# A change to a kernel

A Trainium2 kernel in raw Bass. Each change is traced through the code before it is run; then its result is given, and at the end why.

## The inputs

From the reference program:

~~~python
kernel_name = 'mk_adj_resnorm_d2_adj_256_7b468e'
~~~

The reference program's inputs, by name, type and shape:

~~~text
x: float32 [16, 1024, 256]
adj: float32 [1024, 1024]
L0_gnn_para: float32 [1, 256, 32, 32]
L0_gnn_kv_w: float32 [256, 512]
L1_gnn_W1: float32 [512, 256]
L1_gnn_b1: float32 [512]
L1_gnn_g1: float32 [512]
L1_gnn_be1: float32 [512]
L1_gnn_W2: float32 [256, 512]
L1_gnn_b2: float32 [256]
L1_gnn_g2: float32 [256]
L1_gnn_be2: float32 [256]
~~~

## The kernel

This version passes the check below. Parts that the changes do not touch are left out, as marked.

~~~python
import concourse.bass as bass
from concourse import mybir
from contextlib import ExitStack
import itertools
F32 = mybir.dt.float32
F32R = mybir.dt.float32r
ALU = mybir.AluOpType
ACT = mybir.ActivationFunctionType
AX = mybir.AxisListType
P = 128
BANK = 512
HEADS = 4
EPS = 1e-5
def wait(eng, sem, count):
    if isinstance(count, int) and count <= 0:
        return
    eng.wait_ge(sem, count)
# ... lines 18 to 24 left out
def row_moments(nc, dve, stats, part, mean, veps, n, part_done, veps_done, base, sign=1.0):
# ... lines 26 to 30 left out
    nc.vector.tensor_scalar(mean, part[:, 0, :], 0.5 * sign, None, ALU.mult).then_inc(part_done, 1)
    nc.vector.tensor_tensor(part[:, 1, :], part[:, 1, :], part[:, 1, :], ALU.mult).then_inc(part_done, 1)
    wait(dve, part_done, base + 5)
    nc.vector.scalar_tensor_tensor(part[:, 2, :], part[:, 2, :], 4.0 / n, part[:, 1, :], ALU.mult, ALU.add)\
        .then_inc(part_done, 1)
    wait(dve, part_done, base + 6)
    nc.vector.tensor_scalar(veps, part[:, 2, :], 0.25, EPS, ALU.mult, ALU.add).then_inc(veps_done, 1)
def attention_layer(nc, x, adj, para, kv_w, sums, x1):
    B, N, C = x.shape
    T = N // P
    CT = C // P
    HD = C // HEADS
    NH = N // BANK
    SCALE = (1.0 + 1e-6) / (HD ** 0.5 + 1e-6)
    WR, DR, AR, PR = 3, 3, 2, 4
    PAIRS = T // 2
    SG = P // 4
    SN = N // 4
    SQ = SN // P
    MAX_HALVES = [[[0, 2, 1], [2, 1, 1, 1, 0], [2, 1, 1, 1, 1], [1, 1, 0, 0, 0]]] + \
# ... lines 51 to 56 stand in the diff
    adj_v = adj.rearrange("(p t) m -> t p m", t=T)
    sums_v = sums.rearrange("(p t) -> p t", t=T)
    sums_row = sums.rearrange("(o n) -> o n", o=1).broadcast_to([P, N])
    para_v = para.rearrange("o (c p) h w -> p (o c) (h w)", p=P)
    kvw_v = kv_w.rearrange("(c p) n -> p c n", p=P)
    with ExitStack() as ctx:
        def sb(name, shape, dt=F32):
            return ctx.enter_context(nc.sbuf_tensor(name, shape, dt))
        def pb(name, shape):
            return ctx.enter_context(nc.psum_tensor(name, shape, F32))
        def sem(name):
            return ctx.enter_context(nc.semaphore(name))
        ident = sb("ident", [P, P])
        neg_para = sb("neg_para", [P, CT, N])
        kvw_hi = sb("kvw_hi", [P, CT, 2 * C], F32R)
        kvw_lo = sb("kvw_lo", [P, CT, 2 * C], F32R)
        adj_ring = sb("adj_ring", [P, AR, N])
        scr = sb("scr", [P, DR, N])
        w_hi = sb("w_hi", [P, WR, N], F32R)
        w_lo = sb("w_lo", [P, WR, N], F32R)
        x32 = sb("x32", [P, T, C])
        x_hi = sb("x_hi", [P, T, C], F32R)
        x_lo = sb("x_lo", [P, T, C], F32R)
        xT_hi = sb("xT_hi", [P, CT, N], F32R)
        xT_lo = sb("xT_lo", [P, CT, N], F32R)
        cb = sb("cb", [P, N])
        csum = sb("csum", [P, T])
        ka = [sb(f"ka{h}", [P, N], F32R) for h in range(HEADS)]
        kb = [sb(f"kb{h}", [P, N], F32R) for h in range(2)]
        qa = [sb(f"qa{h}", [P, N], F32R) for h in range(HEADS)]
        qb = [sb(f"qb{h}", [P, N], F32R) for h in range(HEADS)]
        v = sb("v", [P, T, C])
        probs = sb("probs", [P, PR, N])
        psum = sb("psum", [P, 2, N])
        ones = sb("ones_a", [P, SG])
        rden = sb("rden", [P, 2, T])
        res = sb("res", [P, T, C])
        heads_t = sb("heads_t", [P, 2, BANK])
        mxs = sb("mxs", [P, T])
        mx2 = sb("mx2", [P, NH, T])
        stats = sb("stats", [P, T, 6])
        neg_mean = sb("neg_mean", [P, T])
        part = sb("part", [P, 3, T])
        veps = sb("veps", [P, T])
        rstd = sb("rstd", [P, T])
        shift = sb("shift", [P, T])
        neg_half = sb("neg_half", [P, T])
        sc_ps = pb("sc_ps", [P, 2, N])
        pv_ps = pb("pv_ps", [P, 2, BANK])
        mx_ps = pb("mx_ps", [P, 2, BANK])
        def own(h):
            return slice(HD * (h % 2), HD * (h % 2) + HD)
# ... lines 109 to 119 stand in the diff
        qa_in = [sem(f"qa_in{h}") for h in range(HEADS)]
        kb_in = [sem(f"kb_in{h}") for h in range(2)]
        block = ctx.enter_context(nc.Block())
        @block.sync
        def _(sp):
            def load_adj(b, n):
                wait(sp, s["w_done"], 8 * b + n - 1)
                sp.dma_start(adj_ring[:, n % AR, :], adj_v[n]).then_inc(adj_in[n % AR], 16)
            def load_x(b):
                wait(sp, s["xt_ready"], 2 * b)
                wait(sp, s["x_split"], b)
                sp.dma_start(x32[:, :, :], x_v[b]).then_inc(s["x_in"], 16)
            def spread_sums(b):
                wait(sp, s["xhi_done"], T * (b + 1))
                sp.dma_start(sums_v, csum[:, :]).then_inc(s["sums_out"], 16)
                wait(sp, s["sums_out"], 16 * (b + 1))
                wait(sp, s["abs_done"], 8 * b)
                sp.dma_start(cb[:, :], sums_row).then_inc(s["cb_in"], 16)
            def copy_kb(b, h):
                wait(sp, s["kh_done"], 4 * b + h + 1)
                if h > 1:
                    wait(sp, s["row_done"], 4 * b + h)
                elif h == 0:
                    wait(sp, s["row_done"], 4 * b)
                sp.dma_start(kb[h % 2][own(h), :].bitcast(F32), ka[h][own(h), :].bitcast(F32))\
                    .then_inc(kb_in[h % 2], 16)
            def copy_qa(b, h):
                wait(sp, s["qh_done"], 4 * b + h + 1)
                sp.dma_start(qa[h][other(h), :].bitcast(F32), qa[h][own(h), :].bitcast(F32)).then_inc(qa_in[h], 16)
            def store_x1(b):
                wait(sp, s["res_done"], b + 1)
                sp.dma_start(x1_v[b], res[:, :, :]).then_inc(s["x1_out"], 16)
            def body(b, last):
                load_adj(b, 4)
                if not last:
                    load_x(b + 1)
                for n in range(5, T):
                    load_adj(b, n)
                copy_qa(b, 1)
                copy_kb(b, 1)
                copy_qa(b, 2)
                copy_qa(b, 3)
                if not isinstance(b, int) or b > 0:
                    store_x1(b - 1)
                wait(sp, s["x1_out"], 16 * b)
                sp.dma_start(res[:, :, :], res_v[b]).then_inc(s["res_in"], 16)
                if not last:
                    load_adj(b + 1, 0)
                    load_adj(b + 1, 1)
                copy_kb(b, 2)
                if not last:
                    spread_sums(b + 1)
                copy_kb(b, 3)
                if not last:
# ... lines 174 to 180 stand in the diff
            spread_sums(0)
            sp.dma_start(neg_para[:, :, :], para_v).then_inc(s["para_in"], 16)
            load_adj(0, 2)
            load_adj(0, 3)
            sp.wait_ge(s["kq_set"], 2 * HEADS)
            copy_kb(0, 0)
            over_batches(sp, B, body)
            store_x1(B - 1)
            wait(sp, s["x1_out"], 16 * B)
        @block.gpsimd
        def _(pool):
            pool.memset(ident[:, :], 0.0).then_inc(s["ident_set"], 1)
            pool.wait_ge(s["ident_set"], 1)
            pool.affine_select(out=ident[:, :], in_=ident[:, :], compare_op=ALU.not_equal, fill=1.0, base=0,
                               pattern=[[-1, P]], channel_multiplier=1).then_inc(s["ident_set"], 1)
            pool.memset(neg_half[:, :], -0.5).then_inc(s["ident_set"], 1)
            pool.wait_ge(s["ident_set"], 3)
            for k in range(2 + HEADS):
                if k:
                    pool.wait_ge(s["kq_set"], k)
                operand, h = (kb[k], k) if k < 2 else (qb[k - 2], k - 2)
                pool.memset(operand[other(h), :].bitcast(F32), 0.0).then_inc(s["kq_set"], 1)
            for h in range(2):
                pool.wait_ge(s["kq_set"], 2 + HEADS + h)
                one = other(h).start
                pool.memset(kb[h][one:one + T, :].bitcast(F32), 1.0).then_inc(s["kq_set"], 1)
            pool.wait_ge(s["kq_set"], 2 * HEADS)
            def rsqrt(b):
                wait(pool, s["veps_done"], b + 1)
# ... lines 210 to 212 left out
                pool.tensor_tensor(shift[:, :], neg_mean[:, :], rstd[:, :], ALU.mult).then_inc(s["rstd_done"], 1)
            def split_x(b):
                wait(pool, s["ql_done"], 4 * b)
                wait(pool, s["xhi_done"], T * (b + 1))
                pool.tensor_tensor(x_lo[:, :, :], x32[:, :, :], x_hi[:, :, :].bitcast(F32), ALU.subtract)\
                    .then_inc(s["x_split"], 1)
            def q_low(b, h):
# ... lines 220 to 223 left out
                wait(pool, s["qr_done"], 2 * b + h // 2 + 1)
                pool.tensor_tensor(qb[h][own(h), :], scr[own(h), h // 2, :], qa[h][own(h), :].bitcast(F32),
                                   ALU.subtract).then_inc(s["ql_done"], 1)
            def body(b, last):
                if not isinstance(b, int) or b > 0:
                    rsqrt(b - 1)
                for h in range(HEADS):
                    q_low(b, h)
                if not last:
                    split_x(b + 1)
                    wait(pool, s["x_split"], b + 2)
                wait(pool, s["ql_done"], 4 * b + 4)
                for h in range(HEADS):
                    for k in range(1, POOL_ADDS + 1):
                        done = POOL_ADDS * (4 * b + h) + k - 1
                        if k == 1:
                            wait(pool, s["sum_ready"], 4 * b + h - 1)
                        else:
                            wait(pool, s["pool_added"], done)
# ... lines 243 to 250 stand in the diff
        def _(act):
            def xt_high(b, half):
                wait(act, s["xt_ready"], 2 * b + half + 1)
                nc.scalar.activation(xT_hi[:, :, half * BANK:(half + 1) * BANK], mx_ps[:, :, :], ACT.Copy)\
                    .then_inc(s["xth_done"], 1)
            def distance(b, n):
                if n == 0:
                    wait(act, s["cb_in"], 16 * (b + 1))
                    wait(act, s["ql_done"], 4 * b)
                else:
                    wait(act, s["wlo_done"], 8 * b + n - 2)
                nc.scalar.activation(scr[:, n % DR, :], cb[:, :], ACT.Abs, bias=csum[:, n:n + 1], scale=-1.0)\
                    .then_inc(s["abs_done"], 1)
            def tanh_half(b, n):
                wait(act, s["abs_done"], 8 * b + n + 1)
                d = scr[:, n % DR, :]
                nc.scalar.activation(d, d, ACT.Tanh, scale=0.5 / C).then_inc(s["tanh_done"], 1)
# ... lines 268 to 274 stand in the diff
                nc.scalar.activation(ka[h][own(h), :], src[own(h), :, :].rearrange("p a n -> p (a n)"), ACT.Copy)\
                    .then_inc(s["kh_done"], 1)
            def q_first(b):
                wait(act, s["qt_done"], 3 * b + 1)
                nc.scalar.activation(qa[0][own(0), 0:BANK], scr[own(0), 0, 0:BANK], ACT.Relu).then_inc(s["q_first"], 1)
            def q_high(b, h):
                wait(act, s["qt_done"], 3 * b + h // 2 + 2)
                cols = slice(0 if h else BANK, N)
                nc.scalar.activation(qa[h][own(h), cols], scr[own(h), h // 2, cols], ACT.Relu).then_inc(s["qh_done"], 1)
            def relu_q(b, c):
                wait(act, s["qh_done"], 4 * b + 2 * c + 2)
                if c == 0:
                    wait(act, s["q_doubled"], b + 1)
                nc.scalar.activation(scr[:, c, :], scr[:, c, :], ACT.Relu).then_inc(s["qr_done"], 1)
            def v_copy(b, j):
                wait(act, s["v_ready"], 2 * b + j + 1)
                nc.scalar.activation(v[:, 4 * j:4 * j + 4, :], mx_ps[:, :, :].rearrange("p a (m c) -> p (a m) c", m=2),
                                     ACT.Copy).then_inc(s["v_evac"], 1)
            def exponential(b, h, i):
# ... lines 294 to 300 left out
                else:
                    wait(act, s["pool_added"], POOL_ADDS * (4 * b + h) + max(1, i - PR))
                nc.scalar.activation(probs[:, i % PR, :], sc_ps[:, t % 2, :], ACT.Exp, scale=SCALE)\
                    .then_inc(s["exp_done"], 1)
            def head_copy(b, h):
                wait(act, s["pv_done"], 32 * b + 8 * h + 8)
                wait(act, s["back_ready"], 4 * b + h - 1)
                wait(act, s["denT_ready"], 4 * b + h)
                nc.scalar.activation(heads_t[:, h % 2, :], pv_ps[:, h % 2, :], ACT.Copy).then_inc(s["copied_out"], 1)
            def den_copy(b, h):
                wait(act, s["sum_ready"], 4 * b + h + 1)
                wait(act, s["back_ready"], 4 * b + h)
                nc.scalar.activation(heads_t[:, (h + 1) % 2, 0:SN], pv_ps[:, h % 2, 0:SN], ACT.Copy)\
                    .then_inc(s["den_copied"], 1)
            def normalise(b, tiles=range(T)):
                wait(act, s["rstd_done"], 2 * b + 2)
                for n in tiles:
                    last = nc.scalar.activation(res[:, n, :], res[:, n, :], ACT.Identity, bias=shift[:, n:n + 1],
                                                scale=rstd[:, n:n + 1])
# ... lines 320 to 326 stand in the diff
                    nc.scalar.activation(x_hi[:, n, :], x32[:, n, :], ACT.Copy, accum_out=csum[:, n:n + 1])\
                        .then_inc(s["xhi_done"], 1)
            def prepare(b, h, p):
                if h == 2 and p:
                    distance(b, p - 1)
                    tanh_half(b, p - 1)
                if (h, p) == (3, 0):
                    xt_high(b, 0)
                    w_high(b, 0)
                if (h, p) == (3, 1):
                    xt_high(b, 1)
                    w_high(b, 1)
                if (h, p) == (3, 2):
                    w_high(b, 2)
                    distance(b, 3)
                    tanh_half(b, 3)
                    k_high(b, 0)
                    k_high(b, 1)
            def body(b, last):
                before = not isinstance(b, int) or b > 0
                if before:
# ... lines 348 to 362 stand in the diff
                w_high(b, 7)
                q_first(b)
                q_high(b, 0)
                q_high(b, 1)
                relu_q(b, 0)
                q_high(b, 2)
                q_high(b, 3)
                v_copy(b, 0)
                relu_q(b, 1)
                if not last:
                    x_high(b + 1, range(0, 3))
                k_high(b, 2)
                k_high(b, 3)
                if not last:
                    x_high(b + 1, range(3, 6))
                v_copy(b, 1)
                if not last:
                    x_high(b + 1, range(6, T))
                for h in range(HEADS):
                    for p in range(PAIRS):
                        exponential(b, h, 2 * p)
                        exponential(b, h, 2 * p + 1)
                        if before and h == 0 and p < 2:
                            normalise(b - 1, range(4 * p, 4 * p + 4))
                        if not last:
                            prepare(b + 1, h, p)
                        if h and p == 0:
# ... lines 390 to 396 stand in the diff
            distance(0, 0)
            tanh_half(0, 0)
            distance(0, 1)
            tanh_half(0, 1)
# ... lines 401 to 412 stand in the diff
            normalise(B - 1)
        @block.vector
        def _(dve):
            dve.memset(ones[:, :], 1.0).then_inc(s["consts_set"], 1)
            kvw32 = scr[:, 0, :].rearrange("p (c n) -> p c n", c=CT)
            dve.wait_ge(s["kvw_in"], 16)
            nc.vector.tensor_copy(kvw_hi[:, :, :], kvw32).then_inc(s["consts_set"], 1)
            dve.wait_ge(s["consts_set"], 2)
            nc.vector.tensor_tensor(kvw_lo[:, :, :], kvw32, kvw_hi[:, :, :].bitcast(F32), ALU.subtract)\
                .then_inc(s["consts_set"], 1)
            def xt_low(b, half):
                wait(dve, s["xth_done"], 2 * b + half + 1)
                cols = slice(half * BANK, (half + 1) * BANK)
                nc.vector.tensor_tensor(xT_lo[:, :, cols], mx_ps[:, :, :], xT_hi[:, :, cols].bitcast(F32),
                                        ALU.subtract).then_inc(s["xtl_done"], 1)
            def weigh(b, n):
                wait(dve, s["tanh_done"], 8 * b + n + 1)
                wait(dve, adj_in[n % AR], 16 * (4 * b + n // AR + 1))
                d = scr[:, n % DR, :]
# ... lines 432 to 438 stand in the diff
                wait(dve, s["kh_done"], 4 * b + h + 1)
                src = (mx_ps, pv_ps)[h // 2]
                nc.vector.tensor_tensor(ka[h][other(h), :], src[own(h), :, :].rearrange("p a n -> p (a n)"),
                                        ka[h][own(h), :].bitcast(F32), ALU.subtract).then_inc(s["kl_done"], 1)
            def q_times_para(b, c):
                if c == 0:
                    for nh in range(NH):
                        wait(dve, s["g_first"], 2 * b + nh + 1)
                        cols = slice(nh * BANK, (nh + 1) * BANK)
                        nc.vector.tensor_tensor(scr[:, 0, cols], sc_ps[:, 0, cols], neg_para[:, 0, cols], ALU.mult)\
                            .then_inc(s["qt_done"], 1)
                    return
                wait(dve, s["g_step"], 8 * b + 8)
                nc.vector.tensor_tensor(scr[:, c, :], sc_ps[:, c, :], neg_para[:, c, :], ALU.mult)\
                    .then_inc(s["qt_done"], 1)
            def double_q(b):
                wait(dve, s["qt_done"], 3 * b + 2)
                nc.vector.tensor_scalar(qa[0][other(0), :], scr[own(0), 0, :], 0.0, None, ALU.max)\
                    .then_inc(s["q_doubled"], 1)
            def maxima(b, h, tiles):
                for n in tiles:
# ... lines 460 to 469 left out
                if h and T - 1 in tiles:
# ... lines 471 to 473 left out
            def maxima_row(b, h):
# ... lines 475 to 478 left out
                nc.vector.scalar_tensor_tensor(qb[h][r:r + T, :].rearrange("t (u p) -> t u p", p=P),
                                               src.broadcast_to([T, T, P]), -1.0, diagonal.broadcast_to([T, T, P]),
                                               ALU.mult, ALU.mult)\
# ... lines 482 to 492 left out
            def add_head(b, h):
                wait(dve, s["back_ready"], 4 * b + h + 1)
                wait(dve, s["rden_done"], 4 * b + h + 1)
                if h == 0:
                    wait(dve, s["res_in"], 16 * (b + 1))
                for n in range(T):
                    out = res[:, n, h * HD:(h + 1) * HD]
                    col = (n % 4) * P + (n // 4) * HD
                    last = nc.vector.scalar_tensor_tensor(out, pv_ps[:, h % 2, col:col + HD],
                                                          rden[:, h % 2, n:n + 1], out, ALU.mult, ALU.add)
# ... lines 503 to 507 left out
            def moments(b):
                wait(dve, s["stats_done"], T * (b + 1))
                row_moments(nc, dve, stats, part, neg_mean[:, :], veps[:, :], C, s["mv_done"], s["veps_done"], 6 * b,
                            sign=-1.0)
            def body(b, last):
                before = not isinstance(b, int) or b > 0
                if before:
                    add_last(b - 1, HEADS - 1)
                weigh(b, 4)
                w_low(b, 3)
                weigh(b, 5)
                w_low(b, 4)
                if before:
                    invert_sums(b - 1, HEADS - 1)
                weigh(b, 6)
                w_low(b, 5)
                if before:
                    add_head(b - 1, HEADS - 1)
                weigh(b, 7)
                w_low(b, 6)
# ... lines 528 to 535 stand in the diff
                maxima(b, 0, range(T))
                maxima_row(b, 0)
                k_low(b, 2)
                k_low(b, 3)
                maxima(b, 1, range(T))
                maxima_row(b, 1)
                for h in (1, 2):
                    maxima(b, h + 1, range(0, 1))
                    add_last(b, h - 1)
                    maxima(b, h + 1, range(1, 4))
                    maxima(b, h + 1, range(4, 7))
                    invert_sums(b, h - 1)
                    maxima(b, h + 1, range(7, T))
                    maxima_row(b, h + 1)
                    add_head(b, h - 1)
                    if h == 2 and not last:
                        weigh(b + 1, 0)
                add_last(b, 2)
                if not last:
                    weigh(b + 1, 1)
                    xt_low(b + 1, 0)
                    w_low(b + 1, 0)
                    xt_low(b + 1, 1)
                    weigh(b + 1, 2)
                    w_low(b + 1, 1)
                invert_sums(b, 2)
                if not last:
                    w_low(b + 1, 2)
                    weigh(b + 1, 3)
                    k_low(b + 1, 0)
                    k_low(b + 1, 1)
                add_head(b, 2)
# ... lines 568 to 585 stand in the diff
            add_head(B - 1, HEADS - 1)
            row_stats(B - 1)
            moments(B - 1)
        @block.tensor
        def _(pe):
            def product(out, terms):
                for k, (lhsT, rhs) in enumerate(terms):
                    ins = nc.tensor.matmul(out, lhsT, rhs, start=k == 0, stop=k == len(terms) - 1)
                return ins
            def split_terms(pairs):
                out = []
                for (a_hi, a_lo), (b_hi, b_lo) in pairs:
# ... lines 598 to 604 stand in the diff
                    for q in range(4):
                        ins = nc.tensor.transpose(mx_ps[:, c, q * P:(q + 1) * P],
                                                  x32[:, 4 * half + q, c * P:(c + 1) * P], ident[:, :])
                ins.then_inc(s["xt_ready"], 1)
            def k_terms(c, nh):
                ws = slice(c * P, (c + 1) * P)
                cols = slice(nh * BANK, (nh + 1) * BANK)
                return split_terms([((kvw_hi[:, k, ws], kvw_lo[:, k, ws]), (xT_hi[:, k, cols], xT_lo[:, k, cols]))
                                    for k in range(CT)])
            def k_product(b):
                wait(pe, s["xtl_done"], 2 * b + 2)
                wait(pe, s["row_done"], 4 * b)
                for nh in range(NH):
                    ins = product(mx_ps[:, nh, :], k_terms(0, nh))
                ins.then_inc(s["k_ready"], 1)
            def k_piece(b, nh, piece):
                if nh == 0 and piece == 0:
                    wait(pe, s["res_added"], 4 * b)
                terms = k_terms(1, nh)
                for k in range(3 * piece, 3 * piece + 3):
# ... lines 625 to 628 left out
            def v_product(b, j, tiles=range(4), part=(0, 6)):
                if j == 0:
                    wait(pe, s["kl_done"], 4 * b + 2)
                else:
                    wait(pe, s["v_evac"], 2 * b + 1)
                for m in tiles:
                    rows = slice((4 * j + m) * P, (4 * j + m + 1) * P)
                    terms = split_terms([((xT_hi[:, k, rows], xT_lo[:, k, rows]),
                                          (kvw_hi[:, k, C:2 * C], kvw_lo[:, k, C:2 * C])) for k in range(CT)])
# ... lines 638 to 642 left out
            def g_product(b):
                before = not isinstance(b, int) or b > 0
                wait(pe, s["exp_done"], 32 * b)
                wait(pe, s["x_split"], b + 1)
                for n in range(T):
                    wait(pe, s["wlo_done"], 8 * b + n + 1)
                    for c in range(CT):
                        ch = slice(c * P, (c + 1) * P)
                        for nh in range(NH):
                            cols = slice(nh * BANK, (nh + 1) * BANK)
                            terms = split_terms([((x_hi[:, n, ch], x_lo[:, n, ch]),
                                                  (w_hi[:, n % WR, cols], w_lo[:, n % WR, cols]))])
# ... lines 655 to 659 left out
                    ins.then_inc(s["g_step"], 1)
                    if before and n == 1:
                        sum_up(b - 1, HEADS - 1)
                    if before and n == 2:
                        transpose_sums(b - 1, HEADS - 1)
                    if before and n == 3:
                        transpose_back(b - 1, HEADS - 1)
            def max_scores(b, h, n, halves=range(NH)):
                if h == 0:
                    if n == 0:
                        wait(pe, s["q_first"], b + 1)
                        wait(pe, s["q_doubled"], b + 1)
                        wait(pe, s["kl_done"], 4 * b + 1)
                    if n * P == BANK:
                        wait(pe, s["qh_done"], 4 * b + 1)
                    if n < 2:
                        wait(pe, s["qt_done"], 3 * b + n + 2)
                    else:
                        wait(pe, s["max_done"], 64 * b + 2 * (n - 1))
                elif n == 0 and 0 in halves:
                    wait(pe, s["row_done"], 4 * b + h)
                    wait(pe, qa_in[h], 16 * (b + 1))
                    wait(pe, s["kl_done"], 4 * b + h + 1)
# ... lines 683 to 697 left out
            def scores(b, h, i, parts=(0, 1), halves=range(NH)):
                t = 8 * h + i
                if 0 in parts and 0 in halves:
                    wait(pe, s["exp_done"], 32 * b + t - 1)
                    if t < 2:
                        wait(pe, s["qt_done"], 3 * b + t + 2)
                    if t == 1:
                        wait(pe, s["row_done"], 4 * b + 1)
                    if i == 0 and h:
                        wait(pe, qa_in[h], 16 * (b + 1))
                        wait(pe, s["kl_done"], 4 * b + h + 1)
# ... lines 709 to 721 left out
            def values(b, h, i):
                t = 8 * h + i
                wait(pe, s["exp_done"], 32 * b + t + 1)
                if i == 0 and h < 2:
                    wait(pe, s["v_evac"], 2 * b + 2)
                    wait(pe, s["kl_done"], 4 * b + 4)
# ... lines 728 to 760 left out
            def body(b, last):
# ... lines 762 to 775 left out
                for h in range(HEADS):
                    more = h + 1 < HEADS
# ... lines 778 to 808 left out
                values(b, HEADS - 1, T - 2)
                values(b, HEADS - 1, T - 1)
            pe.wait_ge(s["ident_set"], 3)
            transpose_x(0, 0)
            transpose_x(0, 1)
            pe.wait_ge(s["consts_set"], 3)
            k_product(0)
            pe.wait_ge(s["kq_set"], 2 * HEADS)
            over_batches(pe, B, body)
            sum_up(B - 1, HEADS - 1)
            transpose_sums(B - 1, HEADS - 1)
            transpose_back(B - 1, HEADS - 1)
def aggregate_layer(nc, x1, adj, w1, b1, g1, be1, w2, ident, pre, w2_hi, w2_lo, scale1, shift1, pre1):
    B, N, C = x1.shape
    H = w1.shape[0]
    T, CT, HT, NH = N // P, C // P, H // P, N // BANK
# ... lines 825 to 830 left out
    with ExitStack() as ctx:
# ... lines 832 to 844 left out
        w1_hi = sb("w1_hi", [P, CT, H], F32R)
        w1_lo = sb("w1_lo", [P, CT, H], F32R)
# ... lines 847 to 849 left out
        agg_hi = sb("agg_hi", [P, CT, N], F32R)
        agg_lo = sb("agg_lo", [P, CT, N], F32R)
# ... lines 852 to 868 left out
        ag_ps = pb("ag_ps", [P, NH, CT, BANK])
        pre_ps = pb("pre_ps", [P, HT, BANK])
        s = {n: sem("b_" + n) for n in (
            "w1_in", "w2_in", "w2_ready", "w2h_done", "w2l_done", "vec_in", "consts_set", "aug_done", "diag_done", "rowsum_done", "colsum_done", "deg_done",
# ... lines 873 to 881 left out
        def _(sp):
# ... lines 883 to 903 left out
            sp.wait_ge(s["w1_ready"], CT)
# ... lines 905 to 910 left out
        def _(pool):
            pool.memset(ident[:, :], 0.0).then_inc(s["consts_set"], 1)
            pool.memset(ones[:, :], 1.0).then_inc(s["consts_set"], 1)
            pool.memset(neg_half[:, :], -0.5).then_inc(s["consts_set"], 1)
            pool.wait_ge(s["consts_set"], 3)
            pool.affine_select(out=ident[:, :], in_=ident[:, :], compare_op=ALU.not_equal, fill=1.0, base=0,
                               pattern=[[-1, P]], channel_multiplier=1).then_inc(s["consts_set"], 1)
            pool.wait_ge(s["consts_set"], 4)
            for t in range(T):
# ... lines 920 to 923 left out
                pool.tensor_tensor(block_diag[:, t, :], blk, ident[:, :], ALU.mult).then_inc(s["diag_done"], 1)
# ... lines 925 to 933 left out
        def _(act):
            for t in range(T):
# ... lines 936 to 938 left out
                nc.scalar.activation(junk[:, :], adjs[:, t, :], ACT.Copy, accum_out=rowsum[:, t:t + 1])\
                    .then_inc(s["rowsum_done"], 1)
                act.wait_ge(s["at_ready"], t + 1)
                nc.scalar.activation(at32[:, :, t * P:(t + 1) * P],
                                     ag_ps[:, t % 2, :, :].rearrange("p c (m n) -> p (c m) n", n=P), ACT.Copy)\
                    .then_inc(s["atc_done"], 1)
                if t == 0:
                    for c in range(CT):
                        act.wait_ge(s["w1_ready"], c + 1)
                        nc.scalar.activation(w1_hi[:, c, :], pre_ps[:, c, :], ACT.Copy).then_inc(s["w1h_done"], 1)
            for m in range(T):
                act.wait_ge(s["at_scaled"], m + 1)
                nc.scalar.activation(a_hi[:, m, :], at32[:, m, :], ACT.Copy).then_inc(s["ath_done"], 1)
            act.wait_ge(s["w2_ready"], 1)
            nc.scalar.activation(w2_hi[:, :, :].rearrange("p t o -> p (t o)"),
                                 pre_ps[:, 0:2, :].rearrange("p a n -> p (a n)"), ACT.Copy).then_inc(s["w2h_done"], 1)
            act.wait_ge(s["vec_in"], 48)
            def pair(g, last):
                for e in range(2):
                    b = 2 * g + e
                    for j in range(NH):
                        wait(act, s["ag_ready"], 2 * b + j + 1)
                        nc.scalar.activation(agg_hi[:, :, j * BANK:(j + 1) * BANK], ag_ps[:, j, :, :], ACT.Copy)\
# ... lines 962 to 971 left out
        def _(dve):
# ... lines 973 to 979 left out
            for t in range(T):
# ... lines 981 to 983 left out
                if t == 0:
                    for c in range(CT):
# ... lines 986 to 1000 left out
            for t in range(T):
                nc.vector.tensor_scalar(block_diag[:, t, :], ident[:, :], dinv[:, t:t + 1], None, ALU.mult)\
# ... lines 1003 to 1009 left out
            for m in range(T):
                nc.vector.scalar_tensor_tensor(at32[:, m, :], at32[:, m, :], dinv[:, m:m + 1],
                                               pre_ps[:, 2:4, :].rearrange("p c n -> p (c n)"), ALU.mult, ALU.mult)\
# ... lines 1013 to 1044 left out
            nc.vector.tensor_tensor(scale1[:, :], g1s[:, :], rstd[:, :], ALU.mult).then_inc(s["scale_done"], 1)
            dve.wait_ge(s["scale_done"], 1)
            nc.vector.tensor_tensor(shift1[:, :], mv[:, :, 0], scale1[:, :], ALU.mult).then_inc(s["shift_done"], 1)
# ... lines 1048 to 1050 left out
        def _(pe):
            pe.wait_ge(s["consts_set"], 4)
            for t in range(T):
# ... lines 1054 to 1060 left out
                if t == 0:
                    pe.wait_ge(s["w1_in"], 16)
                    for c in range(CT):
# ... lines 1064 to 1073 left out
            pe.wait_ge(s["w1l_done"], CT)
# ... lines 1075 to 1081 left out
            def first_aggregate():
                for m in range(T):
                    pe.wait_ge(s["atl_odd" if m % 2 else "atl_even"], m // 2 + 1)
                    for j in range(NH):
                        cols = slice(j * BANK, (j + 1) * BANK)
                        for c in range(CT):
# ... lines 1088 to 1093 left out
            def pair(g, last):
                for e in range(2):
                    b = 2 * g + e
                    wait(pe, s["x1l_done"], b + 1)
                    first = isinstance(b, int) and b == 0
                    if first:
                        first_aggregate()
                    for j in () if first else range(NH):
                        wait(pe, s["agl_done"], 2 * b + j - 1)
                        cols = slice(j * BANK, (j + 1) * BANK)
                        for c in range(CT):
# ... lines 1105 to 1113 left out
                    for j in range(NH):
                        wait(pe, s["agl_done"], 2 * b + j + 1)
                        cols = slice(j * BANK, (j + 1) * BANK)
                        for t in range(HT):
                            wait(pe, s["pre_done"], 8 * b + 4 * j + t - 3)
                            for c in range(CT):
                                hid = slice(t * P, (t + 1) * P)
                                terms = [(w1_hi, agg_hi), (w1_lo, agg_hi), (w1_hi, agg_lo)]
                                for k, (l, r) in enumerate(terms):
                                    ins = nc.tensor.matmul(pre_ps[:, t, :], l[:, c, hid], r[:, c, cols],
                                                           start=c == 0 and k == 0, stop=c == CT - 1 and k == 2)
                            ins.then_inc(s["pre_ready"], 1)
            over_batches(pe, B // 2, pair)
def stored(b, n):
    return b + n - 2 if isinstance(b, int) and b < 2 else b - 2
def output_layer(nc, pre1, x1, b2, g2, be2, hid, w2_hi, w2_lo, scale1, shift1, scale2, shift2, pre2, y, x1_in):
    B, H, N = pre1.shape
    O = w2_hi.shape[2]
    HT, OT, NH = H // P, O // P, N // BANK
# ... lines 1133 to 1135 left out
    with ExitStack() as ctx:
# ... lines 1137 to 1151 left out
        s = {n: sem("c_" + n) for n in (
            "vec_in", "consts_set", "relu_done", "hh_done", "hl_done",
# ... lines 1154 to 1175 left out
        def _(pool):
            pool.memset(neg_half[:, :], -0.5).then_inc(s["consts_set"], 1)
            pool.wait_ge(s["consts_set"], 1)
# ... lines 1179 to 1203 left out
        def _(dve):
            def split(b, e, j):
                cols = slice(j * BANK, (j + 1) * BANK)
                if isinstance(b, int) and (b, j) == (0, 0):
# ... lines 1208 to 1221 left out
            def pair(g, last):
                for e in range(2):
                    b = 2 * g + e
                    for j in range(NH):
# ... lines 1226 to 1229 left out
                        if not isinstance(b, int) or b or j:
# ... lines 1231 to 1247 left out
            nc.vector.tensor_tensor(scale2[:, :], g2s[:, :], rstd[:, :], ALU.mult).then_inc(s["scale_done"], 1)
            dve.wait_ge(s["scale_done"], 1)
            nc.vector.tensor_tensor(shift2[:, :], mv[:, :, 0], scale2[:, :], ALU.mult).then_inc(s["shift_done"], 1)
# ... lines 1251 to 1253 left out
        def _(pe):
            def pair(g, last):
                for e in range(2):
                    b = 2 * g + e
                    for j in range(NH):
                        first = isinstance(b, int) and (b, j) == (0, 0)
# ... lines 1260 to 1276 left out
def final_layer(nc, x1, pre2, ident, scale2, shift2, y, x1_in, out):
    B, N, C = x1.shape
    T, CT, NH = N // P, C // P, N // BANK
# ... lines 1280 to 1284 left out
    x1_v = x1.rearrange("b (p o t) c -> b p o t c", o=CT, t=T // CT)
    out_v = out.rearrange("b (p o t) c -> b p o t c", o=CT, t=T // CT)
    with ExitStack() as ctx:
# ... lines 1288 to 1292 left out
        z = sb("z", [P, 2, CT, N])
# ... lines 1294 to 1302 left out
        s = {n: sem("d_" + n) for n in (
            "consts_set", "z_done", "zT_ready", "added", "stats_done", "moment_step", "rstd_done", "shift_done",
            "part_done", "veps_done", "y_act", "y_dve", "y_out")}
        y_in = list(x1_in) + [sem(f"d_y_in{b}") for b in range(R, 12)]
        def rows(b):
            if b < R:
                return y[:, b, :, :].rearrange("p (o t) c -> p o t c", o=CT)
            if b < R + R2:
                return y2[:, b - R, :, :].rearrange("p (o t) c -> p o t c", o=CT)
            k = NH * (b - R - R2)
            return pre2[:, :, k:k + NH, :].rearrange("p o j n -> p o (j n)").rearrange("p o (t c) -> p o t c", c=C)
        def row_tile(b, n):
            return rows(b)[:, n // (T // CT), n % (T // CT), :]
# ... lines 1316 to 1319 left out
        def _(sp):
            def load(b):
                wait(sp, s["z_done"], CT * (b - R - R2 + 1))
# ... lines 1323 to 1341 left out
        def _(pool):
            pool.memset(neg_half[:, :], -0.5).then_inc(s["consts_set"], 1)
            pool.wait_ge(s["consts_set"], 1)
            def moments(b):
# ... lines 1346 to 1355 left out
                pool.tensor_scalar(neg_mean[:, :], part[:, 0, :], -0.5, None, ALU.mult).then_inc(step, 1)
                wait(pool, step, base + 4)
                pool.tensor_tensor(part[:, 1, :], part[:, 1, :], part[:, 1, :], ALU.mult).then_inc(step, 1)
                wait(pool, step, base + 5)
                pool.tensor_scalar(part[:, 2, :], part[:, 2, :], 4.0 / C, None, ALU.mult).then_inc(step, 1)
# ... lines 1361 to 1363 left out
                pool.tensor_scalar(veps[:, :], part[:, 2, :], 0.25, EPS, ALU.mult, ALU.add).then_inc(step, 1)
                wait(pool, step, base + 8)
            for b in range(B):
# ... lines 1367 to 1375 left out
                pool.tensor_tensor(shift[:, b % 2, :], neg_mean[:, :], rstd[:, b % 2, :], ALU.mult)\
                    .then_inc(s["shift_done"], 1)
        @block.scalar
        def _(act):
# ... lines 1380 to 1385 left out
            def affine(b):
                wait(act, s["zT_ready"], b - 1)
                for c in range(CT):
# ... lines 1389 to 1400 left out
        def _(dve):
            def normalise(b):
                wait(dve, s["shift_done"], b + 1)
                for n in tiles_of(b)[1]:
                    last = nc.vector.tensor_scalar(row_tile(b, n), row_tile(b, n), rstd[:, b % 2, n:n + 1],
                                                   shift[:, b % 2, n:n + 1], ALU.mult, ALU.add)
                last.then_inc(s["y_dve"], 1)
            for b in range(B):
                wait(dve, s["zT_ready"], b + 1)
                wait(dve, y_in[b % len(y_in)], 16 * (b // len(y_in) + 1))
                nc.vector.tensor_tensor(rows(b), z_ps[:, b % 2, :, :].rearrange("p (o t) c -> p o t c", o=CT),
# ... lines 1412 to 1426 left out
        def _(pe):
            for b in range(B):
                wait(pe, s["added"], b - 1)
                for c in range(CT):
                    wait(pe, s["z_done"], CT * b + c + 1)
# ... lines 1432 to 1435 left out
def program(nc, x, adj, para, kv_w, w1, b1, g1, be1, w2, b2, g2, be2, out):
    B, N, C = x.shape
    H, O = w1.shape[0], w2.shape[0]
# ... lines 1439 to 1475 left out
~~~

## The check

Each version is built for the chip and then run in the instruction-level simulator with its race detector on. The run must end, and the outputs must be finite and agree with the reference within bounds. A version can fail by a data race, a semaphore race, a deadlock, NaN or inf, wrong values, a read of memory that it has not written, or a refusal by the build. The simulator fills memory that was never written with NaN and refuses most reads of bytes that still belong to an earlier tile. The race detector takes semaphore waits and drains, with what follows from them, as order. Queue order serves between TensorE's matmuls and transposes, except in the row-tile case below; on another engine it does not order a compute instruction's write after an earlier compute instruction's read, whatever the distance. It also counts as data races, when nothing orders them, two engines on one PSUM bank and 32-partition quadrant, reads included; two matmuls from different row tiles of one tiling mode into one bank and quadrant; and two Pool instructions in which different Q7 cores both read or both write the same 16 partitions, the cores being counted from each operand's start partition. A wait on an engine's compute instruction covers its earlier compute instructions. Most reads of SBUF or PSUM bytes last written under another tensor's name are refused, padding included.

## Change 1, to the kernel above

~~~diff
--- before.py
+++ after.py
@@ -51,6 +51,7 @@
         2 * [[[0, 1, 1, 1, 1], [1, 1, 1, 1, 0], [2, 1, 1, 1, 1], [1, 1, 0, 0, 0]]]
     SUM_PAIR, DEN_PAIR, BACK_PAIR = 1, 2, 3
     POOL_ADDS = T - 2
+    POOL_TILES = (1, 3, 5)
     x_v = x.rearrange("b (p t) c -> b p t c", t=T)
     res_v = x.rearrange("b (t p) c -> b p t c", p=P)
     x1_v = x1.rearrange("b (t p) c -> b p t c", p=P)
@@ -109,11 +110,11 @@
         def other(h):
             return slice(HD - HD * (h % 2), 2 * HD - HD * (h % 2))
         s = {n: sem(n) for n in (
-            "kvw_in", "para_in", "ident_set", "kq_set", "consts_set", "x_in", "res_in", "x1_out",
+            "kvw_in", "para_in", "ident_set", "kq_set", "consts_set", "x_first", "x_in", "res_in", "x1_out",
             "sums_out", "cb_in", "xt_ready", "k_ready", "g_step", "g_first", "v_ready", "mx_ready", "st_ready", "pv_done",
             "rowT_ready",
             "xth_done", "abs_done", "tanh_done", "whi_done", "kh_done", "qh_done", "v_evac", "exp_done",
-            "xhi_done", "x_split", "xtl_done", "w_done", "wlo_done", "kl_done", "qt_done", "q_first", "q_doubled",
+            "xhi_done", "x_split", "xtl_done", "w_done", "wlo_done", "kl_done", "whp_done", "para_ready", "qt_done", "q_first", "q_doubled",
             "ql_done", "qr_done", "max_done", "merged", "row_done", "pool_added", "acc_done", "sum_ready", "rden_done",
             "copied_out", "den_copied", "denT_ready", "back_ready", "res_added", "stats_done", "mv_done", "veps_done", "rstd_done", "res_done")}
         adj_in = [sem(f"adj_in{i}") for i in range(AR)]
@@ -174,7 +175,8 @@
                     load_adj(b + 1, 2)
                     load_adj(b + 1, 3)
                     copy_kb(b + 1, 0)
-            load_x(0)
+            sp.dma_start(x32[:, 0:4, :], x_v[0][:, 0:4, :]).then_inc(s["x_first"], 16)
+            sp.dma_start(x32[:, 4:T, :], x_v[0][:, 4:T, :]).then_inc(s["x_in"], 16)
             sp.dma_start(scr[:, 0, :].rearrange("p (c n) -> p c n", c=CT), kvw_v).then_inc(s["kvw_in"], 16)
             load_adj(0, 0)
             load_adj(0, 1)
@@ -243,8 +245,19 @@
                         wait(pool, s["exp_done"], 32 * b + 8 * h + k + 1)
                         pool.tensor_tensor(psum[:, h % 2, :], probs[:, 0, :] if k == 1 else psum[:, h % 2, :],
                                            probs[:, k % PR, :], ALU.add).then_inc(s["pool_added"], 1)
+            def w_high_first(n):
+                wait(pool, s["whp_done"], n // 2)
+                wait(pool, s["w_done"], n + 1)
+                wait(pool, s["g_step"], n - WR + 1)
+                pool.tensor_copy(w_hi[:, n % WR, :], scr[:, n % DR, :]).then_inc(s["whp_done"], 1)
             split_x(0)
             pool.wait_ge(s["x_split"], 1)
+            for n in POOL_TILES:
+                w_high_first(n)
+            pool.wait_ge(s["whp_done"], len(POOL_TILES))
+            pool.wait_ge(s["para_in"], 16)
+            pool.tensor_scalar(neg_para[:, :, :], neg_para[:, :, :], -1.0, None, ALU.mult).then_inc(s["para_ready"], 1)
+            pool.wait_ge(s["para_ready"], 1)
             over_batches(pool, B, body)
             rsqrt(B - 1)
         @block.scalar
@@ -268,7 +281,9 @@
             def w_high(b, n):
                 wait(act, s["w_done"], 8 * b + n + 1)
                 wait(act, s["g_step"], 8 * b if n < WR else 8 * b + n - WR + 1)
-                nc.scalar.activation(w_hi[:, n % WR, :], scr[:, n % DR, :], ACT.Copy).then_inc(s["whi_done"], 1)
+                skipped = isinstance(b, int) and b == 0 and n - 1 in POOL_TILES
+                nc.scalar.activation(w_hi[:, n % WR, :], scr[:, n % DR, :], ACT.Copy)\
+                    .then_inc(s["whi_done"], 2 if skipped else 1)
             def k_high(b, h):
                 wait(act, s["k_ready"], 2 * b + h // 2 + 1)
                 src = (mx_ps, pv_ps)[h // 2]
@@ -320,7 +335,10 @@
                 if T - 1 in tiles:
                     last.then_inc(s["res_done"], 1)
             def x_high(b, tiles):
-                wait(act, s["x_in"], 16 * (b + 1))
+                if isinstance(b, int) and b == 0 and T - 1 not in tiles:
+                    wait(act, s["x_first"], 16)
+                else:
+                    wait(act, s["x_in"], 16 * (b + 1))
                 wait(act, s["g_step"], 8 * b)
                 wait(act, s["sums_out"], 16 * b)
                 for n in tiles:
@@ -348,15 +366,20 @@
                     head_copy(b - 1, HEADS - 1)
                 distance(b, 4)
                 tanh_half(b, 4)
-                w_high(b, 3)
+                if before:
+                    w_high(b, 3)
                 distance(b, 5)
                 tanh_half(b, 5)
                 if before:
                     den_copy(b - 1, HEADS - 1)
                 w_high(b, 4)
+                if not before:
+                    k_high(b, 0)
+                    k_high(b, 1)
                 distance(b, 6)
                 tanh_half(b, 6)
-                w_high(b, 5)
+                if before:
+                    w_high(b, 5)
                 distance(b, 7)
                 tanh_half(b, 7)
                 w_high(b, 6)
@@ -390,7 +413,8 @@
                             head_copy(b, h - 1)
                         if h and p == SUM_PAIR:
                             den_copy(b, h - 1)
-            x_high(0, range(T))
+            x_high(0, range(4))
+            x_high(0, range(4, T))
             xt_high(0, 0)
             xt_high(0, 1)
             act.wait_ge(s["consts_set"], 3)
@@ -401,12 +425,9 @@
             w_high(0, 0)
             distance(0, 2)
             tanh_half(0, 2)
-            w_high(0, 1)
-            k_high(0, 0)
-            k_high(0, 1)
-            w_high(0, 2)
             distance(0, 3)
             tanh_half(0, 3)
+            w_high(0, 2)
             over_batches(act, B, body)
             head_copy(B - 1, HEADS - 1)
             den_copy(B - 1, HEADS - 1)
@@ -432,7 +453,10 @@
                 nc.vector.scalar_tensor_tensor(d, d, -1.0, adj_ring[:, n % AR, :], ALU.add, ALU.mult)\
                     .then_inc(s["w_done"], 1)
             def w_low(b, n):
-                wait(dve, s["whi_done"], 8 * b + n + 1)
+                if isinstance(b, int) and b == 0 and n in POOL_TILES:
+                    wait(dve, s["whp_done"], n // 2 + 1)
+                else:
+                    wait(dve, s["whi_done"], 8 * b + n + 1)
                 nc.vector.tensor_tensor(w_lo[:, n % WR, :], scr[:, n % DR, :], w_hi[:, n % WR, :].bitcast(F32),
                                         ALU.subtract).then_inc(s["wlo_done"], 1)
             def k_low(b, h):
@@ -528,8 +552,11 @@
                 w_low(b, 7)
                 if before:
                     row_stats(b - 1)
-                if before:
                     moments(b - 1)
+                else:
+                    k_low(b, 0)
+                    k_low(b, 1)
+                    dve.wait_ge(s["para_ready"], 1)
                 q_times_para(b, 0)
                 double_q(b)
                 q_times_para(b, 1)
@@ -568,18 +595,12 @@
             xt_low(0, 0)
             xt_low(0, 1)
             weigh(0, 0)
+            weigh(0, 1)
             w_low(0, 0)
-            weigh(0, 1)
+            weigh(0, 2)
             w_low(0, 1)
-            weigh(0, 2)
+            weigh(0, 3)
             w_low(0, 2)
-            weigh(0, 3)
-            k_low(0, 0)
-            k_low(0, 1)
-            dve.wait_ge(s["para_in"], 16)
-            nc.vector.tensor_scalar(neg_para[:, :, :], neg_para[:, :, :], -1.0, None, ALU.mult)\
-                .then_inc(s["consts_set"], 1)
-            dve.wait_ge(s["consts_set"], 4)
             over_batches(dve, B, body)
             add_last(B - 1, HEADS - 1)
             invert_sums(B - 1, HEADS - 1)
@@ -598,7 +619,10 @@
                     out += [(a_hi, b_hi), (a_lo, b_hi), (a_hi, b_lo)]
                 return out
             def transpose_x(b, half):
-                wait(pe, s["x_in"], 16 * (b + 1))
+                if isinstance(b, int) and b == 0 and half == 0:
+                    wait(pe, s["x_first"], 16)
+                else:
+                    wait(pe, s["x_in"], 16 * (b + 1))
                 wait(pe, s["xtl_done"], 2 * b + half)
                 wait(pe, s["row_done"], 4 * b)
                 for c in range(CT):
~~~

### Trace

1. The diff, hunk by hunk.
- `POOL_TILES = (1, 3, 5)`, a new constant.
- New semaphores `x_first`, `whp_done`, `para_ready`.
- SP prologue: `load_x(0)` becomes two DMAs into `x32[:, 0:4]` (`x_first`) and `x32[:, 4:T]` (`x_in`).
- Pool: `w_high_first(n)` copies `scr` to `w_hi` for tiles 1, 3, 5. Pool also negates `neg_para`.
- ACT `w_high`: increments `whi_done` by 2 where a tile was skipped.
- ACT `x_high`: waits on `x_first` for the first tiles of batch 0.
- ACT body: `w_high(b, 3)` and `w_high(b, 5)` only if `before`. For batch 0, `k_high(b, 0)` and `k_high(b, 1)` now come after `w_high(b, 4)`.
- ACT prologue: `x_high` in two calls; `w_high(0, 1)` and both `k_high` calls removed; `w_high(0, 2)` moved after tile 3's tanh.
- DVE `w_low`: waits on `whp_done` for pool tiles.
- DVE body: `k_low(0, 0)`, `k_low(0, 1)` and a `para_ready` wait when not `before`.
- DVE prologue: weigh one tile ahead; `k_low` and the negation removed.
- PE `transpose_x`: half 0 of batch 0 waits on `x_first`.

2. Split load. Do counts on `x_in` stay right? The second DMA adds 16, so batch 0 needs 16 and batch 1 needs 32, as before. `x_high(0, range(4))` reads tiles 0 to 3 after `x_first >= 16`; `range(4, T)` includes T-1 and waits `x_in >= 16`. `transpose_x(0, 0)` reads tiles `4 * half + q`, 0 to 3; half 1 takes `x_in`. Each semaphore has one DMA in flight, so the full 16 means landed data. The division of tiles closes this.

3. `whi_done` in batch 0. ACT does tiles 0, 2, 4, 6, 7 with increments 1, 2, 2, 2, 1, giving 1, 3, 5, 7, 8. `w_low` needs n+1: 1, 3, 5, 7, 8. Batch 1 then starts from 8. The sums agree.

4. `whp_done`. `w_low(0, 1)`, `(0, 3)`, `(0, 5)` wait for 1, 2, 3, from `n // 2 + 1`. Pool's own waits are 0, 1, 2. Could tile 3 overwrite `w_hi` slot 0 while tile 0 is still used? Pool waits `g_step` 1; PE's tile 0 product waits `wlo_done` 1, so DVE's read of slot 0 precedes it too. Tile 5 into slot 2 waits `g_step` 3, covering tile 2. These waits order the writes.

5. `scr` slots. `distance(0, 4)` writes slot 1, which Pool reads for tile 1. It waits `wlo_done` 2, and `w_low(0, 1)` waits for `whp_done` 1, so Pool's read is done. `distance(0, 3)` writes slot 0 after `wlo_done` 1; `w_low(0, 0)` itself waits for `w_high(0, 0)`, and `weigh(0, 1)` ahead of it on DVE for `tanh_half(0, 1)`, both of which ACT issued earlier, and for adjacency tile 1, which SP's prologue loads. Moving `w_high(0, 2)` later therefore creates no cycle there.

6. `neg_para`. Pool waits `para_in` 16, negates, posts `para_ready`; DVE waits `para_ready` 1 before `q_times_para(b, 0)`. A `tensor_scalar` in SBUF on GpSimd touches no PSUM. It is reached only after `w_high_first(5)`, which needs `w_done` 6 and `g_step` 3.

7. The `k_high` move. Who waits on `kh_done` early? DVE's `k_low` moves into the body with it. SP's startup is another waiter and is not changed:
`sp.wait_ge(s["kq_set"], 2 * HEADS)`, `copy_kb(0, 0)`, `over_batches(sp, B, body)`.
`copy_kb(0, 0)` opens with `wait(sp, s["kh_done"], 4 * b + h + 1)`, that is `kh_done >= 1`. Is anything needed to reach `k_high(0, 0)` issued by SP behind that wait?

8. ACT in batch 0: the prologue ends with `w_high(0, 2)`, and the body issues `distance(0, 4)`, `tanh_half(0, 4)`, `distance(0, 5)`, `tanh_half(0, 5)`, `w_high(0, 4)`, then `k_high(0, 0)`. `w_high(0, 4)` waits `s["w_done"], 8 * b + n + 1` = 5.

9. The fifth `w_done` is `weigh(0, 4)` on DVE. It waits `adj_in[n % AR], 16 * (4 * b + n // AR + 1)`; with `AR` = 2 that is `adj_in[0] >= 16 * 3 = 48`. SP's prologue issues `load_adj(0, 0)`, `(0, 1)`, `(0, 2)`, `(0, 3)`: slot 0 gets tiles 0 and 2, so `adj_in[0]` reaches 32. The third load of slot 0 is `load_adj(b, 4)`, the first line of SP's body, after `copy_kb(0, 0)`.

10. The ring closes. SP in `copy_kb(0, 0)` waits for `kh_done` 1. ACT, which alone posts it in the printed code through `k_high(0, 0)`, waits in `w_high(0, 4)` for `w_done` 5. DVE in `weigh(0, 4)` waits for `adj_in[0]` 48. That needs `load_adj(0, 4)` from SP, which is held. A sequencer does not pass its own wait, so no schedule avoids it. Before the change, `k_high(0, 0)` stood in the ACT prologue after `w_high(0, 1)`, needing only tiles 0 and 1.

11. Could another issuer load tile 4 or post `kh_done`? `load_adj` is local to the SP function, and its printed calls for batch 0 are 0 to 3 in the prologue and 4 onward in the body. The ACT prologue is wholly visible in the diff and holds no `k_high` any more; `prepare` calls it only for batch b+1. DVE's `weigh(b, 4)` is its first body action in batch 0, since `add_last` is under `before`.

12. Everything before the ring is met cleanly: PE can finish tiles 0 to 2, and `w_low(0, 3)` stands behind the blocked `weigh(0, 4)`. Pool stops in `w_high_first(5)` for want of `w_done` 6.

13. Weighing: the counts, the slot reuse and the split load hold by their waits. The cycle SP, ACT, DVE, SP over `kh_done`, `w_done` and `adj_in[0]` is certain on every schedule, early in batch 0, before any output. The forecast is a deadlock.

Verdict before the run: it deadlocks (chance of passing: 3 in 100).

### Result

The version deadlocked.

~~~text
DeadlockException: Deadlock detected!
simulate(): machine quiescent with 42 timeline(s) still parked — deadlock:
  core 0 I-1742: parked on SemWait { wait: SyncWait { sync_type: semaphore, id: 158, ant_name: Some("adj_in0"), wait_mode: sem_ge_imm, wait_value: Some(48), wait_reg: None }, receive_overhead_ns: 7 }
  core 0 I-2823: parked on SemWait { wait: SyncWait { sync_type: semaphore, id: 132, ant_name: Some("wlo_done"), wait_mode: sem_ge_imm, wait_value: Some(4), wait_reg: None }, receive_overhead_ns: 29 }
~~~

## Trying a fix

Step 10 found it: `adj_in0` at 48 is DVE's `weigh(0, 4)`, and `wlo_done` 4 fits PE's tile 3 behind it. The moved `k_high(0, 0)` set it off. SP must issue tile 4's load before waiting on `kh_done`; moving only that copy keeps the new ACT order.

~~~diff
--- before.py
+++ after.py
@@ -157,4 +157,6 @@
                 for n in range(5, T):
                     load_adj(b, n)
+                if isinstance(b, int) and b == 0:
+                    copy_kb(b, 0)
                 copy_qa(b, 1)
                 copy_kb(b, 1)
@@ -186,5 +188,4 @@
             load_adj(0, 3)
             sp.wait_ge(s["kq_set"], 2 * HEADS)
-            copy_kb(0, 0)
             over_batches(sp, B, body)
             store_x1(B - 1)
~~~

SP now issues tiles 4 to 7 before `kh_done` can hold it. Those loads need `w_done` 3 to 6, which come without the copy, so `w_high(0, 4)` and `k_high(0, 0)` can follow. `kb_in[0]` still gets one increment of 16 in batch 0. The risk lies in left-out PE lines that may need `kb_in[0]` or `kl_done` before `g_product` ends, and in a race the deadlock hid. A pass is likely. Chance of passing: 80 in 100.

The patched version stopped with an error in the simulator.

~~~text
RuntimeError: Attempt to update semaphore #165 d_y_in10 but uncleared and last updated by kb_in1
~~~

### A second try, on top of the first

The first cause stands: `adj_in0` no longer parks anyone, and a fault the deadlock hid shows. The first message's ids, `wlo_done` 132 and `adj_in0` 158, put this layer on 100 to 165, 66 semaphores, where it took 63 before. The last, `kb_in1`, is #165. `d_y_in10` in `final_layer` likely gets that number again because the supply of fresh ones runs out; the allocator and the other layers' totals are left out. The change's `x_first`, `whp_done` and `para_ready` set it off. A repair must give back three without losing a wait. Pool's copies and negation can count on in `kq_set`, from 8 to 12. The first x load can lead `sums_out`, whose stores follow it through `xhi_done`; its later counts then rise by 16.

~~~diff
--- before.py
+++ after.py
@@ -111,9 +111,9 @@
             return slice(HD - HD * (h % 2), 2 * HD - HD * (h % 2))
         s = {n: sem(n) for n in (
-            "kvw_in", "para_in", "ident_set", "kq_set", "consts_set", "x_first", "x_in", "res_in", "x1_out",
+            "kvw_in", "para_in", "ident_set", "kq_set", "consts_set", "x_in", "res_in", "x1_out",
             "sums_out", "cb_in", "xt_ready", "k_ready", "g_step", "g_first", "v_ready", "mx_ready", "st_ready", "pv_done",
             "rowT_ready",
             "xth_done", "abs_done", "tanh_done", "whi_done", "kh_done", "qh_done", "v_evac", "exp_done",
-            "xhi_done", "x_split", "xtl_done", "w_done", "wlo_done", "kl_done", "whp_done", "para_ready", "qt_done", "q_first", "q_doubled",
+            "xhi_done", "x_split", "xtl_done", "w_done", "wlo_done", "kl_done", "qt_done", "q_first", "q_doubled",
             "ql_done", "qr_done", "max_done", "merged", "row_done", "pool_added", "acc_done", "sum_ready", "rden_done",
             "copied_out", "den_copied", "denT_ready", "back_ready", "res_added", "stats_done", "mv_done", "veps_done", "rstd_done", "res_done")}
@@ -134,5 +134,5 @@
                 wait(sp, s["xhi_done"], T * (b + 1))
                 sp.dma_start(sums_v, csum[:, :]).then_inc(s["sums_out"], 16)
-                wait(sp, s["sums_out"], 16 * (b + 1))
+                wait(sp, s["sums_out"], 16 * (b + 2))
                 wait(sp, s["abs_done"], 8 * b)
                 sp.dma_start(cb[:, :], sums_row).then_inc(s["cb_in"], 16)
@@ -178,5 +178,5 @@
                     load_adj(b + 1, 3)
                     copy_kb(b + 1, 0)
-            sp.dma_start(x32[:, 0:4, :], x_v[0][:, 0:4, :]).then_inc(s["x_first"], 16)
+            sp.dma_start(x32[:, 0:4, :], x_v[0][:, 0:4, :]).then_inc(s["sums_out"], 16)
             sp.dma_start(x32[:, 4:T, :], x_v[0][:, 4:T, :]).then_inc(s["x_in"], 16)
             sp.dma_start(scr[:, 0, :].rearrange("p (c n) -> p c n", c=CT), kvw_v).then_inc(s["kvw_in"], 16)
@@ -248,16 +248,16 @@
                                            probs[:, k % PR, :], ALU.add).then_inc(s["pool_added"], 1)
             def w_high_first(n):
-                wait(pool, s["whp_done"], n // 2)
+                wait(pool, s["kq_set"], 2 * HEADS + n // 2)
                 wait(pool, s["w_done"], n + 1)
                 wait(pool, s["g_step"], n - WR + 1)
-                pool.tensor_copy(w_hi[:, n % WR, :], scr[:, n % DR, :]).then_inc(s["whp_done"], 1)
+                pool.tensor_copy(w_hi[:, n % WR, :], scr[:, n % DR, :]).then_inc(s["kq_set"], 1)
             split_x(0)
             pool.wait_ge(s["x_split"], 1)
             for n in POOL_TILES:
                 w_high_first(n)
-            pool.wait_ge(s["whp_done"], len(POOL_TILES))
+            pool.wait_ge(s["kq_set"], 2 * HEADS + len(POOL_TILES))
             pool.wait_ge(s["para_in"], 16)
-            pool.tensor_scalar(neg_para[:, :, :], neg_para[:, :, :], -1.0, None, ALU.mult).then_inc(s["para_ready"], 1)
-            pool.wait_ge(s["para_ready"], 1)
+            pool.tensor_scalar(neg_para[:, :, :], neg_para[:, :, :], -1.0, None, ALU.mult).then_inc(s["kq_set"], 1)
+            pool.wait_ge(s["kq_set"], 2 * HEADS + len(POOL_TILES) + 1)
             over_batches(pool, B, body)
             rsqrt(B - 1)
@@ -338,9 +338,9 @@
             def x_high(b, tiles):
                 if isinstance(b, int) and b == 0 and T - 1 not in tiles:
-                    wait(act, s["x_first"], 16)
+                    wait(act, s["sums_out"], 16)
                 else:
                     wait(act, s["x_in"], 16 * (b + 1))
                 wait(act, s["g_step"], 8 * b)
-                wait(act, s["sums_out"], 16 * b)
+                wait(act, s["sums_out"], 16 * (b + 1))
                 for n in tiles:
                     nc.scalar.activation(x_hi[:, n, :], x32[:, n, :], ACT.Copy, accum_out=csum[:, n:n + 1])\
@@ -456,5 +456,5 @@
             def w_low(b, n):
                 if isinstance(b, int) and b == 0 and n in POOL_TILES:
-                    wait(dve, s["whp_done"], n // 2 + 1)
+                    wait(dve, s["kq_set"], 2 * HEADS + n // 2 + 1)
                 else:
                     wait(dve, s["whi_done"], 8 * b + n + 1)
@@ -558,5 +558,5 @@
                     k_low(b, 0)
                     k_low(b, 1)
-                    dve.wait_ge(s["para_ready"], 1)
+                    dve.wait_ge(s["kq_set"], 2 * HEADS + len(POOL_TILES) + 1)
                 q_times_para(b, 0)
                 double_q(b)
@@ -622,5 +622,5 @@
             def transpose_x(b, half):
                 if isinstance(b, int) and b == 0 and half == 0:
-                    wait(pe, s["x_first"], 16)
+                    wait(pe, s["sums_out"], 16)
                 else:
                     wait(pe, s["x_in"], 16 * (b + 1))
~~~

The layer takes 63 semaphores again, as in the passing kernel, so `d_y_in10` should get the number it had. In `kq_set` each later increment follows the ones already counted; the first sums store is issued only after ACT has seen `sums_out` 16. New risks are a left-out wait on either semaphore and a wrong-value or race fault not yet reached, since the run stopped inside `final_layer`. A pass is likely. Chance of passing: 86 in 100.

The patched version passed the check.

The run confirms the first patch's move of `copy_kb` and the three semaphores given back together, in the simulator only, not on a chip. Each hunk alone is unproven. The patch cures both faults; batch 0's copy now follows the loads of tiles 4 to 7. "A repair must give back three" is not shown: the message names one collision, so fewer might do. The allocator's behaviour was a guess at left-out lines, marked likely. The first try's count of one increment on `kb_in[0]` in batch 0 is wrong: `copy_kb(0, 0)` and `copy_kb(0, 2)` each add 16 there, and the patch keeps both and their order.

## Why change 1 failed

The deciding rule comes from the code: each engine's stream stops at its own wait, so a producer moved behind something that its waiter has yet to issue closes a ring. Before the change `k_high(0, 0)` stood in ACT's prologue and needed nothing from SP's body, so SP's early copy was safe. Real semaphore waits form the cycle, so a chip would hang too (not run); the Trainium skill's page on debugging hangs lists unsatisfiable waits as a cause.

The second rule comes from the simulator's error: a semaphore number that one name has raised and left "uncleared", as the message puts it, may not be updated under another name. The smaller count of the attention layer had kept the later layers clear of that, likely with little to spare.

The trace in hindsight. The forecast of a deadlock was right, and steps 7 to 10 decided it. Step 11's ACT prologue is wholly visible only in the diff and the printed kernel together, since its first `distance` and `tanh_half` calls are not in the diff. Recounted: `whi_done` runs 1, 3, 5, 7, 8; Pool's `g_step` waits for tiles 3 and 5 are 1 and 3; `w_done` stops at 4. The body of `over_batches` is left out, so that batch 0 runs first with an integer `b` was assumed; the results agree. The patched version keeps the split load and Pool's copies, but counts them on `sums_out` and `kq_set`, so its pass supports the placing of those waits rather than the new names. The trace named no second fault: step 1 listed three new semaphores, and no step asked whether the kernel had room for them.

To carry over. When a producing instruction moves later on its engine, list every waiter on its semaphore on all engines, and check that nothing the new position needs is issued behind one of those waits, as the load of adjacency tile 4 was here. When a change adds semaphores, count them against what the later layers of the kernel need.
